# A change to a kernel

A Trainium2 kernel in raw Bass. Each change is traced through the code before it is run; then its result is given, and at the end why.

## The inputs

The reference program's inputs, by name, type and shape:

~~~text
L0_attn_x: float32 [4, 1024, 256]
L0_attn_mask: bool [512, 512]
L0_attn_Wq: float32 [256, 256]
L0_attn_Wk: float32 [256, 256]
L0_attn_Wv: float32 [256, 256]
L0_attn_Wout: float32 [256, 256]
L0_ffn_gate_w: float32 [10, 256]
L0_ffn_gate_b: float32 [10]
L0_ffn_expert_w: float32 [8, 256, 256]
L0_ffn_expert_b: float32 [8, 256]
L1_attn_Wq: float32 [256, 256]
L1_attn_Wk: float32 [16, 256]
L1_attn_Wv: float32 [16, 256]
L1_ffn_w_freq_real: float32 [256, 256]
L1_ffn_w_freq_imag: float32 [256, 256]
L1_ffn_bias: float32 [256]
~~~

## The kernel

This version passes the check below. Parts that the changes do not touch are left out, as marked.

~~~python
from contextlib import ExitStack
import numpy as np
import concourse.bass as bass
from concourse import mybir
F32 = mybir.dt.float32
BF16 = mybir.dt.bfloat16
U32 = mybir.dt.uint32
ALU = mybir.AluOpType
ACT = mybir.ActivationFunctionType
AX = mybir.AxisListType
P = 128
B, S, D, H = 4, 1024, 256, 16
DH = D // H
KC = D // P
TILES = B * S // P
CHUNK = 4
CHUNKS = TILES // CHUNK
CT = CHUNK * P
HG = 4
GROUPS = B * H // HG
GF = HG * DH
HALVES = 2 * GROUPS
HQ = S // 2
KT = S // P
# ... lines 25 to 29 left out
VW = 32
EXPERTS, NULLS = 8, 2
GATES = EXPERTS + NULLS
EPS = 1e-5
SCALE = DH ** -0.5
SCRATCH = 9216
def ge(engine, semaphore, value):
    if isinstance(value, int) and value <= 0:
        return
    engine.wait_ge(semaphore, value)
def ge_bare(engine, semaphore, value):
# ... lines 41 to 47 stand in the diff
    def then(self, instruction, bare=False):
        instruction.then_inc(self.semaphore, 1)
        self.count += 1
        (ge_bare if bare else ge)(self.engine, self.semaphore, self.base + self.count)
def chunk_loop(engine, body, first, last=CHUNKS - 1, chain=None, per_chunk=0):
    lead, loops = 1, (CHUNKS - 4) // 2
    for c in range(first, lead):
        body(0, c)
    before = chain.count if chain else 0
    with engine.Fori(0, loops) as J:
        if chain:
            chain.base, chain.count = J * (2 * per_chunk), before
        body(J, lead)
        body(J, lead + 1)
        assert not chain or chain.count == before + 2 * per_chunk, (chain.count, before)
    if chain:
        chain.base = (loops - 1) * 2 * per_chunk
    for c in range(lead + 2 * loops, last + 1):
        body(0, c)
def on(J, u, by=0):
    return not isinstance(J, int) or 0 <= u + by < CHUNKS
class Memory:
    def __init__(self, nc, ctx):
        def sb(name, shape, dt=F32):
            return ctx.enter_context(nc.sbuf_tensor(name, shape, dt))
# ... lines 73 to 75 left out
        self.mean = sb("mean_first", [P, TILES])
        self.rstd = sb("rstd_first", [P, TILES])
# ... lines 78 to 80 left out
        self.scratch = sb("scratch", [P, SCRATCH])
# ... lines 82 to 93 left out
        self.bias = sb("bias_sb", [1, D])
# ... lines 95 to 97 left out
        self.minus_half = sb("minus_half", [P, CHUNK])
        self.minus_one = sb("minus_one", [P, CHUNK])
        self.ones = sb("ones_row", [1, P])
        self.psum = ctx.enter_context(nc.psum_tensor("psum", [P, 8, 512], F32))
class Loads:
    def __init__(self, nc, ctx):
        def sem(name):
            return ctx.enter_context(nc.semaphore(name))
# ... lines 106 to 111 left out
def setup(nc, m, io, loads):
    with ExitStack() as ctx:
        block = ctx.enter_context(nc.Block())
        @block.sync
        def _(sp):
            for c in range(2):
                load_x(sp, m, io, c, loads.x_first[c])
# ... lines 119 to 125 left out
        def _(dve):
            dve.memset(m.eps[:, :], EPS)
            dve.memset(m.minus_half[:, :], -0.5)
            dve.memset(m.minus_one[:, :], -1.0)
            dve.memset(m.ones[:, :], 1.0)
def load_x(sp, m, io, c, semaphore):
    x_view = io["x"].rearrange("(t p) d -> p t d", p=P)
    sp.dma_start(m.x[:, c * CHUNK:(c + 1) * CHUNK, :], x_view[:, c * CHUNK:(c + 1) * CHUNK, :]).then_inc(semaphore, 16)
def load_later_weights(sp, m, io, loads):
    for dst, name in zip(dft_views(m), ("dft_cos", "dft_sin", "dft_minus_cos", "w_real", "w_imag")):
        sp.dma_start(dst, chunked(io[name])).then_inc(loads.dft, 16)
        loads.n_dft += 16
    rest = [(m.gate_b[:, :], io["gate_b"]), (m.bias[:, :], io["bias"]),
# ... lines 139 to 143 left out
    for dst, src in rest:
        sp.dma_start(dst, src).then_inc(loads.rest, 16)
        loads.n_rest += 16
class Stacks:
    EARLY_HALVES, EARLY_GROUPS = 3, 2
    def __init__(self, nc, ctx, m, layer, q_dram, k_dram):
        self.m, self.shared, self.q_dram, self.k_dram = m, layer == 1, q_dram, k_dram
        self.q_loaded = [ctx.enter_context(nc.semaphore(f"q_loaded{i}_{layer}")) for i in range(4)]
        self.k_loaded = [ctx.enter_context(nc.semaphore(f"k_loaded{i}_{layer}")) for i in range(2)]
    def of_group(self, dram, g):
        b, hg = g // (GROUPS // B), g % (GROUPS // B)
        return dram[bass.ds(b, 1), :, bass.ds(hg * GF, GF), :].rearrange("o s (h d) t -> d (o s) h t", h=HG)
    def load_q(self, sp, J, r):
        slot, qh = r % 4, r % 2
        src = self.of_group(self.q_dram, 2 * J + r // 2)[:, :, :, qh * HQ:(qh + 1) * HQ]
        for j, part in enumerate(Q_PARTS):
            sp.dma_start(self.m.q_stack[j * DH:(j + 1) * DH, slot, :, :],
                         src[:, part, :, :]).then_inc(self.q_loaded[slot], 16)
    def load_k(self, sp, J, r):
        slot = r % 2
        if self.shared:
            b = (2 * J + r) // (GROUPS // B)
            src = self.k_dram[bass.ds(b, 1), :, :, :].rearrange("o s (h d) t -> d (o s) h t", h=1)
        else:
            src = self.of_group(self.k_dram, 2 * J + r)
        for j, part in enumerate(K_PARTS):
            one = src[:, part, :, :]
            if self.shared:
                one = one.to_broadcast([DH, HG, S])
            sp.dma_start(self.m.k_stack[j * DH:(j + 1) * DH, slot, :, :], one).then_inc(self.k_loaded[slot], 16)
def dft_views(m):
    flat = m.z[:, :, :, :].rearrange("p g t n -> p (g t n)")
    W = KC * D
    return [flat[:, i * W:(i + 1) * W].rearrange("p (c n) -> p c n", c=KC) for i in range(7)]
def projection(nc, m, layer, stacks, io, loads=None):
# ... lines 179 to 184 left out
    with ExitStack() as ctx:
        def sem(name):
            return ctx.enter_context(nc.semaphore(f"{name}_{layer}"))
        stats_ready, rstd_ready, xln_ready = sem("stats_ready"), sem("rstd_ready"), sem("xln_ready")
        xt_full, xt_ready = sem("xt_full"), sem("xt_ready")
# ... lines 190 to 195 left out
        stored = [sem("q_stored"), sem("k_stored")]
# ... lines 197 to 199 left out
        W = CHUNK * D
        xln = [cut(i * W, W).rearrange("p (t d) -> p t d", t=CHUNK) for i in range(2)]
# ... lines 202 to 206 left out
        mv = ctx.enter_context(nc.sbuf_tensor(f"mv_{layer}", [P, 2, CHUNK, 2], F32))
        var = ctx.enter_context(nc.sbuf_tensor(f"var_{layer}", [P, CHUNK], F32))
        rstd = ctx.enter_context(nc.sbuf_tensor(f"rstd_{layer}", [P, 2, CHUNK], F32))
        blocks, rows = (KC, KB), (P, KR)
        banks = (Q_BANK, K_BANK)
        def in_psum(i):
            return m.psum[0:rows[i], banks[i]:banks[i] + blocks[i], :]
        def at(J, u):
            return 2 * J + u, u % 2, J + u // 2, u % 2
        block = ctx.enter_context(nc.Block())
        @block.sync
        def _(sp):
            def body(J, u):
# ... lines 220 to 232 stand in the diff
                    sp.wait_ge(low[i], c + 1)
                    dst = dram[bass.ds(b, 1), :, :, qh * CT:(qh + 1) * CT]
                    if i == 1 and shared:
                        sp.dma_start(dst.rearrange("o s r t -> r (o s) t"),
                                     parts[i][0:KR, :, 0, :]).then_inc(stored[i], 16)
                    else:
                        sp.dma_start(dst.rearrange("o s (c r) t -> r (o s c) t", r=P),
                                     parts[i][:, :, :, :].rearrange("p s c t -> p (s c) t")).then_inc(stored[i], 16)
            if loads:
                for c in range(2, CHUNKS):
                    load_x(sp, m, io, c, loads.x_rest)
                load_later_weights(sp, m, io, loads)
            chunk_loop(sp, body, 0)
            sp.wait_ge(stored[0], 16 * CHUNKS)
            sp.wait_ge(stored[1], 16 * CHUNKS)
            if loads:
                sp.wait_ge(loads.rest, loads.n_rest)
        @block.gpsimd
        def _(pool):
            chain = Chain(pool, pool_steps)
            def body(J, u):
# ... lines 254 to 257 left out
                chain.then(pool.tensor_tensor(var[:, :], mv[:, nxt, :, 1], m.eps[:, :], ALU.add))
                pool.tensor_tensor(rstd[:, nxt, :], var[:, :], m.minus_half[:, :], ALU.pow).then_inc(rstd_ready, 1)
            chunk_loop(pool, body, -2, chain=chain, per_chunk=1)
# ... lines 261 to 267 left out
        def _(dve):
            chain = Chain(dve, dve_steps)
            def body(J, u):
                c = 2 * J + u
                if on(J, u, 1):
                    nxt = (u + 1) % 2
                    dve.wait_ge(rstd_ready, c + 2)
                    ge(dve, xt_ready, c)
                    for t in range(CHUNK):
                        ins = dve.tensor_scalar(xln[nxt][:, t, :], m.x[:, bass.ds((c + 1) * CHUNK + t, 1), :],
                                                mv[:, nxt, t, 0:1], rstd[:, nxt, t:t + 1], ALU.subtract, ALU.mult)
                    ins.then_inc(xln_ready, 1)
                    if not shared:
                        dve.tensor_copy(m.mean[:, bass.ds((c + 1) * CHUNK, CHUNK)], mv[:, nxt, :, 0])
                        dve.tensor_copy(m.rstd[:, bass.ds((c + 1) * CHUNK, CHUNK)], rstd[:, nxt, :])
                if on(J, u, 2):
                    if loads and isinstance(J, int):
                        sem, n = (loads.x_first[c + 2], 16) if c + 2 < 2 else (loads.x_rest, 16 * (CHUNKS - 2))
                        dve.wait_ge(sem, n)
                    if loads and not isinstance(J, int):
                        dve.wait_ge(loads.x_rest, 16 * (CHUNKS - 2))
                    for t in range(CHUNK):
                        ins = dve.bn_stats(bn[:, t, :], m.x[:, bass.ds((c + 2) * CHUNK + t, 1), :])
                    chain.then(ins, bare=True)
                    for t in range(CHUNK):
                        ins = dve.bn_aggr(mv[:, u % 2, t, :], bn[:, t, :])
# ... lines 294 to 296 left out
                for i in range(2):
                    r = slice(0, rows[i])
                    dve.wait_ge(high[i], c + 1)
                    dve.tensor_tensor(rests[i][r, 0:blocks[i], :], in_psum(i), parts[i][r, 0, 0:blocks[i], :],
                                      ALU.subtract).then_inc(rest[i], 1)
                    dve.wait_ge(middle[i], c + 1)
                    dve.tensor_tensor(parts[i][r, 2, 0:blocks[i], :], rests[i][r, 0:blocks[i], :],
                                      parts[i][r, 1, 0:blocks[i], :], ALU.subtract).then_inc(low[i], 1)
            chunk_loop(dve, body, -2, chain=chain, per_chunk=1)
        @block.scalar
        def _(act):
            def take_high(i, c):
                act.wait_ge(full[i], c + 1)
                ge(act, stored[i], 16 * c)
# ... lines 311 to 316 left out
            def body(J, u):
# ... lines 318 to 322 left out
                if on(J, u, 1):
                    act.wait_ge(xt_full, c + 2)
                    ge(act, v_full, c)
# ... lines 326 to 331 left out
                if shared:
                    dst = m.v[:, bass.ds(b * (GROUPS // B), 1), qh * CHUNK:(qh + 1) * CHUNK, 0:DH]
                    act.copy(dst.rearrange("p o t n -> p (o t) n"), v_new[:, :, 0:DH]).then_inc(v_copied, 1)
                    return
                for hg in range(GROUPS // B):
                    dst = m.v[:, bass.ds(b * (GROUPS // B) + hg, 1), qh * CHUNK:(qh + 1) * CHUNK, :]
                    ins = act.copy(dst.rearrange("p o t n -> p (o t) n"), v_new[:, :, hg * GF:(hg + 1) * GF])
                ins.then_inc(v_copied, 1)
            chunk_loop(act, body, -1)
        @block.tensor
        def _(pe):
            def body(J, u):
                c, par, _, _ = at(J, u)
                nxt = (u + 1) % 2
                if on(J, u):
                    pe.wait_ge(xt_ready, c + 1)
                    for i, w in enumerate((wq, wk)):
                        ge(pe, rest[i], c)
# ... lines 350 to 355 left out
                if on(J, u, 1):
                    pe.wait_ge(xln_ready, c + 2)
                    ge(pe, xt_ready, c + 1)
                    for t in range(CHUNK):
                        for k in range(KC):
                            ins = pe.transpose(m.psum[:, XT_BANK + k, t * P:(t + 1) * P],
                                               xln[nxt][:, t, k * P:(k + 1) * P], m.ident[:, :])
                    ins.then_inc(xt_full, 1)
                if not on(J, u):
                    return
                ge(pe, v_copied, c)
# ... lines 367 to 374 left out
            chunk_loop(pe, body, -1)
def attention(nc, m, layer, stacks, loads=None):
    shared = layer == 1
    S_BANK, ST_BANK, ST_BANKS, PV_BANK = 0, 4, 3, 7
    P_SLOTS = 4
    UNITS = HG * QT
    with ExitStack() as ctx:
        def sem(name):
            return ctx.enter_context(nc.semaphore(f"{name}_{layer}"))
# ... lines 384 to 415 left out
        def fold_copies(act):
            for i, (dst, scale) in enumerate(((a_t, 1.0 / D), (nb_t, 1.0 / D), (m.fold[:, :, :], 1.0))):
                act.wait_ge(transforms, i + 1)
                act.activation(dst, m.psum[:, FOLD_BANKS[i], :].rearrange("p (c n) -> p c n", c=KC), ACT.Copy,
                               scale=scale).then_inc(scaled if i < 2 else folded, 1)
# ... lines 421 to 442 left out
        def loop(engine, period, chain=None, per_period=0):
            for n in range(FIRST, LOOP_FROM):
                period(0, n)
            before = chain.count if chain else 0
            with engine.Fori(0, LOOPS) as J:
                if chain:
                    chain.base, chain.count = J * (PER * per_period), before
                for r in range(LOOP_FROM, LOOP_FROM + PER):
                    period(J, r)
                assert not chain or chain.count == before + PER * per_period
            if chain:
                chain.base = (LOOPS - 1) * PER * per_period
            for n in range(LOOP_FROM + PER * LOOPS, LAST + 1):
                period(0, n)
# ... lines 457 to 464 left out
        def _(sp):
            def period(J, r):
# ... lines 467 to 469 left out
                if not static or stacks.EARLY_HALVES <= n + 3 < HALVES:
                    stacks.load_q(sp, J, r + 3)
                if r % 2 == 0 and (not static or (n >= 2 and n // 2 + 1 < GROUPS)):
                    stacks.load_k(sp, J, r // 2 + 1)
                if not static or 0 <= n + 1 < HALVES:
                    nxt = (r + 1) % 2
                    sp.wait_ge(parts_ready, n + 2)
                    for s in range(PARTS):
                        dst = m.q_stack[ROWS + s:ROWS + s + 1, (r + 1) % 4, :, :]
                        sp.dma_start(dst.rearrange("o h (t q) -> o (h t) q", q=P),
                                     max_parts[:, nxt, s, :]).then_inc(max_loaded[nxt], 16)
            loop(sp, period)
        @block.gpsimd
        def _(pool):
            def v_copy(J, r):
                ge(pool, pv_done, (2 * J + r - 1) * 2 * KT)
                if shared:
                    b = (2 * J + r) // (GROUPS // B)
                    src = m.v[:, bass.ds(b * (GROUPS // B), 1), :, 0:DH].rearrange("p o t (h d) -> p (o t) h d", h=1)
                    src = src.to_broadcast([P, KT, HG, DH])
                else:
                    src = m.v[:, bass.ds(2 * J + r, 1), :, :].rearrange("p o t (h d) -> p (o t) h d", h=HG)
                pool.tensor_copy(m.v_group[:, r % 2, :, :, 0:DH], src).then_inc(v_ready, 1)
# ... lines 493 to 498 left out
        def _(pe):
            def item(J, r, kind, unit, index, slot, half_r, last_unit_in_front=False):
                ge(pe, item_done, index if kind == "max" and last_unit_in_front else index - 1)
# ... lines 502 to 519 left out
            def pv(J, r, s):
                n = PER * J + r
                pe.wait_ge(exp_done, n * (KT * HG) + HG * (s + 1))
                if s == 0:
                    pe.wait_ge(v_ready, n // 2 + 1 if isinstance(J, int) else 2 * J + r // 2 + 1)
                    ge(pe, zt_ready, n)
# ... lines 526 to 530 left out
            def st(J, r, s, h):
# ... lines 532 to 537 left out
                last = i - ST_BANKS if i >= ST_BANKS else {0: -2, 1: -1, 2: -3}[i]
                ge(pe, exp_done, n * (KT * HG) + last + 1)
# ... lines 540 to 568 left out
            loop(pe, period)
        @block.scalar
        def _(act):
            if loads:
                fold_copies(act)
            def take_out(J, r):
                n = PER * J + r
                act.wait_ge(pv_done, n * KT)
                if not (isinstance(J, int) and n - 3 < 0):
                    act.wait_ge(item_done, start_of(J, r) - 2 * FULL + out_item(LOOP_FROM) + 1
                                if not isinstance(J, int) else starts[n - 2] + out_item(n - 2) + 1)
                act.copy(zt[(r - 1) % 2], m.psum[:, PV_BANK, :]).then_inc(zt_ready, 1)
            def period(J, r):
# ... lines 582 to 586 left out
                for s in range(KT):
                    ge(act, pv_done, n * KT + s - P_SLOTS + 1)
                    for h in range(HG):
                        i = s * HG + h
                        act.wait_ge(st_full, n * (KT * HG) + i + 1)
                        act.activation(probs[s % P_SLOTS][:, h, :], m.psum[:, ST_BANK + i % ST_BANKS, :], ACT.Exp,
                                       scale=SCALE).then_inc(exp_done, 1)
                        if s == 1 and h == 0 and r - 1 >= 0:
                            take_out(J, r)
            loop(act, period)
        @block.vector
        def _(dve):
            chain = Chain(dve, dve_steps)
            def period(J, r):
                for s, kind, unit, index, slot in ring(J, r):
# ... lines 602 to 607 left out
                    elif kind == "max":
                        par = (r + 1) % 2
                        n = PER * J + r
                        ge(dve, max_loaded[par], 48 * (2 * J + (r + 1) // 2))
                        row = banks[0:UNITS, 0, 0:P]
                        chain.then(dve.tensor_copy(max_parts[:, par, 0, :], row))
                        ins = dve.tensor_tensor(max_rest[:, :], row, max_parts[:, par, 0, :], ALU.subtract)
                        ins.then_inc(item_done, 1)
                        dve.wait_ge(item_done, index + 1)
                        chain.then(dve.tensor_copy(max_parts[:, par, 1, :], max_rest[:, :]))
                        dve.tensor_tensor(max_parts[:, par, 2, :], max_rest[:, :], max_parts[:, par, 1, :],
                                          ALU.subtract).then_inc(parts_ready, 1)
                    else:
                        sums = banks[:, 0, :].rearrange("p (g w) -> p g w", w=VW)
                        par = (r - 1) % 2
                        chain.then(dve.reciprocal(inverse[:, par, :], sums[:, :, DH]))
                        qh = (r - 1) % 2
                        g = 2 * J + (r - 1) // 2
                        dst = m.z[:, bass.ds(g, 1), qh * QT:(qh + 1) * QT, :].rearrange(
                            "p o t (h d) -> p (o t h) d", d=DH)
                        inv = inverse[:, par, :].rearrange("p (g o) -> p g o", o=1).to_broadcast([P, UNITS, DH])
                        dve.tensor_tensor(dst, sums[:, :, 0:DH], inv, ALU.mult).then_inc(item_done, 1)
            loop(dve, period, chain, 3)
def mixture(nc, m):
    ZT_BANK, U_BANK, XT_BANK, GATE_BANK, E_BANK = 0, 1, 2, 3, 4
    PAIRS = TILES // 2
    SETS = EXPERTS // 2
    W = 2 * D
    GATE_STEP = 16
    with ExitStack() as ctx:
        def sem(name):
            return ctx.enter_context(nc.semaphore(f"mix_{name}"))
        zs_ready, zt_full, zt_ready, u_full, u_ready = (
            sem("zs_ready"), sem("zt_full"), sem("zt_ready"), sem("u_full"), sem("u_ready"))
        u_stats, u_rstd, x1_stats, x1_rstd = sem("u_stats"), sem("u_rstd"), sem("x1_stats"), sem("x1_rstd")
        xln_ready, xt_full, xt_ready = sem("xln_ready"), sem("xt_full"), sem("xt_ready")
        gate_full, shifted, exps_ready, weights_ready = (
# ... lines 645 to 651 stand in the diff
            return m.scratch[:, start * W:(start + 1) * W].rearrange("p (t d) -> p t d", t=2)
        def by_chunk(start):
# ... lines 654 to 667 stand in the diff
        index, real, kept, share = (sb(name, [P, 2, 2]) for name in ("index", "real", "kept", "share"))
        total = sb("total", [P, 2])
        picks = sb("picks", [P, 2, 2, EXPERTS])
        weights = sb("weights", [P, 2, 2, EXPERTS])
        wt = sb("wt", [EXPERTS, 2, 2, P])
        def over(ap, n):
            return ap.rearrange("p (a o) -> p a o", o=1).to_broadcast([ap.shape[0], ap.shape[1], n])
        def loop(engine, body, chain=None, per_pair=0):
            first, lead, loops = -3, 2, (PAIRS - 6) // 2
            for p in range(first, lead):
                body(0, p)
            before = chain.count if chain else 0
            with engine.Fori(lead // 2, lead // 2 + loops) as J:
                if chain:
                    chain.base, chain.count = (J - lead // 2) * (2 * per_pair), before
                body(J, 0)
                body(J, 1)
                assert not chain or chain.count == before + 2 * per_pair, (chain.count, before)
            if chain:
                chain.base = (loops - 1) * 2 * per_pair
            for p in range(lead + 2 * loops, PAIRS + 1):
                body(0, p)
        def on(J, r, by):
            return not isinstance(J, int) or 0 <= r + by < PAIRS
        block = ctx.enter_context(nc.Block())
        @block.gpsimd
        def _(pool):
# ... lines 695 to 702 stand in the diff
                    take_rstd(1, y_stats, y_rstd, p)
                if on(J, r, 3):
                    pair = p + 3
                    b, qt = pair // (KT // 2), pair % (KT // 2) * 2
                    ge(pool, zt_full, pair - 1)
                    for t in range(2):
                        src = m.z[:, bass.ds(b * (GROUPS // B), GROUPS // B), bass.ds(qt + t, 1), :]
                        ins = pool.tensor_copy(zs[(r + 3) % 2][:, t, :].rearrange("p (g n) -> p g n", g=GROUPS // B),
                                               src.rearrange("p g o n -> p g (o n)"))
                    ins.then_inc(zs_ready, 1)
# ... lines 713 to 719 stand in the diff
                for s in sets:
                    use = 2 * SETS * p + SETS * t + s
                    ge(pe, set_read, use - SETS + 1)
                    for half in range(2):
                        for k in range(KC):
                            ins = pe.matmul(m.psum[:, E_BANK + s, half * D:(half + 1) * D], xt[par][:, k, t, :],
                                            m.expert_w[:, k, 2 * s + half, :], start=(k == 0), stop=(k == KC - 1))
                    ins.then_inc(set_full, 1)
            def turn(bank, src):
                for k in range(KC):
                    for t in range(2):
                        ins = pe.transpose(m.psum[:, bank, (2 * k + t) * P:(2 * k + t + 1) * P],
                                           src[:, t, k * P:(k + 1) * P], m.ident[:, :])
                return ins
            def body(J, r):
                p, par, nxt = 2 * J + r, r % 2, (r + 1) % 2
                if on(J, r, 1):
                    pe.wait_ge(xln_ready, p + 2)
                    ge(pe, bias_ready, p + 1)
                    turn(XT_BANK, xln[nxt]).then_inc(xt_full, 1)
                if on(J, r, 2):
                    pe.wait_ge(zs_ready, p + 3)
                    ge(pe, zt_ready, p + 2)
# ... lines 743 to 745 left out
                if on(J, r, 1):
                    pe.wait_ge(xt_ready, p + 2)
                    ge(pe, wt_ready, p + 1)
# ... lines 749 to 753 left out
                if on(J, r, 2):
                    pe.wait_ge(zt_ready, p + 3)
                    ge(pe, u_ready, p + 2)
# ... lines 757 to 771 left out
                    experts(p, par, 1, range(2, 3))
                if on(J, r, 1):
                    pe.wait_ge(wt_ready, p + 2)
                    for t in range(2):
                        ins = pe.matmul(m.psum[:, XT_BANK, t * D:(t + 1) * D], wt[:, nxt, t, :], m.expert_b[:, :],
                                        start=True, stop=True)
                    ins.then_inc(bias_full, 1)
                if on(J, r, 0):
                    experts(p, par, 1, range(3, SETS))
            loop(pe, body)
        @block.scalar
# ... lines 783 to 790 stand in the diff
                    act.copy(flat(xt[nxt]), m.psum[:, XT_BANK, :]).then_inc(xt_ready, 1)
                if on(J, r, 2):
                    act.wait_ge(zt_full, p + 3)
                    ge(act, u_full, p + 1)
                    act.copy(flat(zt[par]), m.psum[:, ZT_BANK, :]).then_inc(zt_ready, 1)
# ... lines 796 to 808 stand in the diff
            chain = Chain(dve, dve_steps)
            step = chain.then
            def x_pair(pair):
                return m.x[:, bass.ds(2 * pair, 2), :]
            def statistics(k, src, done):
                dve.bn_stats(bn[k][:, 0, :], src(0))
# ... lines 815 to 825 stand in the diff
                gate_b = m.gate_b[:, :].rearrange("p (o n) -> p o n", o=1).to_broadcast([P, 2, GATES])
                step(dve.tensor_tensor(logits[:, :, :], new, gate_b, ALU.add), bare=True)
                dve.max(top_logits[:, 0, :], logits[:, 0, :])
                step(dve.max(top_logits[:, 1, :], logits[:, 1, :]))
                dve.tensor_tensor(logits[:, :, :], logits[:, :, :], over(top_logits[:, :, 0], GATES),
                                  ALU.subtract).then_inc(shifted, 1)
            def gate_weights(p, nxt):
                dve.wait_ge(exps_ready, p + 2)
                step(dve.tensor_reduce(exps_sum[:, :], exps[:, :, :], AX.X, ALU.add))
                step(dve.reciprocal(inverse[:, :], exps_sum[:, :]))
                step(dve.tensor_tensor(gates[:, :, :], exps[:, :, :], over(inverse[:, :], GATES), ALU.mult), bare=True)
                dve.max(top[:, 0, :], gates[:, 0, :])
                step(dve.max(top[:, 1, :], gates[:, 1, :]), bare=True)
                dve.max_index(where[:, 0, :], top[:, 0, :], gates[:, 0, :])
                step(dve.max_index(where[:, 1, :], top[:, 1, :], gates[:, 1, :]))
                step(dve.tensor_copy(index[:, :, :], where[:, :, 0:2]))
                step(dve.tensor_scalar(real[:, :, :], index[:, :, :], float(EXPERTS), None, ALU.is_lt))
                step(dve.tensor_tensor(kept[:, :, :], top[:, :, 0:2], real[:, :, :], ALU.mult))
                step(dve.tensor_reduce(total[:, :], kept[:, :, :], AX.X, ALU.add))
                step(dve.scalar_tensor_tensor(out=total[:, :], in0=total[:, :], scalar=0.0, in1=total[:, :],
                                              op0=ALU.is_equal, op1=ALU.add))
                step(dve.reciprocal(inverse[:, :], total[:, :]))
                step(dve.tensor_tensor(share[:, :, :], kept[:, :, :], over(inverse[:, :], 2), ALU.mult))
                picks_flat = picks[:, :, :, :].rearrange("p t j e -> p (t j) e")
                experts = m.index[:, :].rearrange("p (o e) -> p o e", o=1).to_broadcast([P, 4, EXPERTS])
                step(dve.tensor_tensor(picks_flat, experts, over(index[:, :, :].rearrange("p t j -> p (t j)"), EXPERTS),
                                       ALU.is_equal))
                step(dve.tensor_tensor(picks_flat, picks_flat, over(share[:, :, :].rearrange("p t j -> p (t j)"), EXPERTS),
                                       ALU.mult))
                dve.tensor_tensor(weights[:, nxt, :, :], picks[:, :, 0, :], picks[:, :, 1, :],
                                  ALU.add).then_inc(weights_ready, 1)
            def add_experts(p, par, t, sets):
                for s in sets:
                    use = 2 * SETS * p + SETS * t + s
                    if s == 0 and t == 0:
                        dve.wait_ge(weights_ready, p + 1)
                        dve.wait_ge(bias_ready, p + 1)
                        ge(dve, y_stats, p)
# ... lines 864 to 866 left out
                        dve.wait_ge(even_added, use)
                    start = y_bias[par] if s == 0 else even
                    dve.scalar_tensor_tensor(out=even[:, t, :], in0=bank[:, 0:D], scalar=weights[:, par, t, 2 * s:2 * s + 1],
                                             in1=start[:, t, :], op0=ALU.mult, op1=ALU.add).then_inc(even_added, 1)
                    w = weights[:, par, t, 2 * s + 1:2 * s + 2]
                    if s == 0:
                        ins = dve.tensor_scalar(odd[:, t, :], bank[:, D:], w, None, ALU.mult)
                    else:
                        dve.wait_ge(set_read, use)
                        ins = dve.scalar_tensor_tensor(out=odd[:, t, :], in0=bank[:, D:], scalar=w, in1=odd[:, t, :],
                                                       op0=ALU.mult, op1=ALU.add)
# ... lines 878 to 897 stand in the diff
                    dve.wait_ge(first_normal, p + 3)
                    dve.wait_ge(u_full, p + 3)
                    new = m.psum[:, U_BANK, :].rearrange("p (t d) -> p t d", t=2)
                    dve.tensor_tensor(u, new, first_ln, ALU.add).then_inc(u_ready, 1)
                    ge_bare(dve, u_ready, p + 3)
                    statistics(0, lambda t: u[:, t, :], u_stats)
                if now:
                    add_experts(p, par, 0, range(2, 3))
                if on(J, r, 1):
                    gate_weights(p, nxt)
# ... lines 908 to 930 stand in the diff
        def sem(name):
            return ctx.enter_context(nc.semaphore(f"spec_{name}"))
        z_stats, z_rstd, x_stats, x_rstd, y_stats, y_rstd = (
            sem("z_stats"), sem("z_rstd"), sem("x_stats"), sem("x_rstd"), sem("y_stats"), sem("y_rstd"))
        z_normal, x_added, xln_ready, xt_full, xt_ready, y_full, y_normal = (
            sem("z_normal"), sem("x_added"), sem("xln_ready"), sem("xt_full"), sem("xt_ready"), sem("y_full"),
            sem("y_normal"))
        res_ready = sem("res_ready")
        stored = [sem(f"stored{i}") for i in range(2)]
        dve_steps, pool_steps = sem("dve_steps"), sem("pool_steps")
        W = CHUNK * D
        def tiles(i):
            return m.scratch[:, i * W:(i + 1) * W].rearrange("p (t d) -> p t d", t=CHUNK)
        xln, zn, yn, res = tiles(0), tiles(1), [tiles(2), tiles(3)], [tiles(4), tiles(5)]
        xt = [m.scratch[:, (6 + i) * W:(7 + i) * W].rearrange("p (c t) -> p c t", c=KC) for i in range(2)]
        def sb(name, shape):
            return ctx.enter_context(nc.sbuf_tensor(f"spec_{name}", shape, F32))
        bn = [sb(f"bn{i}", [P, CHUNK, 6]) for i in range(3)]
        mv = [sb(f"mv{i}", [P, 2, CHUNK, 2]) for i in range(3)]
        var = [sb(f"var{i}", [P, CHUNK]) for i in range(3)]
        minus_mean = [sb(f"minus_mean{i}", [P, CHUNK]) for i in range(3)]
        rstd = [sb(f"rstd{i}", [P, 2, CHUNK]) for i in range(3)]
        shift = [sb(f"shift{i}", [P, 2, CHUNK]) for i in range(3)]
        FIRST, LAST = -3, CHUNKS
        block = ctx.enter_context(nc.Block())
        @block.gpsimd
        def _(pool):
            chain = Chain(pool, pool_steps)
            def take_rstd(k, par, stats, ready, count):
                pool.wait_ge(stats, count)
                ge(pool, ready, count - 1)
                pool.tensor_tensor(minus_mean[k][:, :], mv[k][:, par, :, 0], m.minus_one[:, :], ALU.mult)
                chain.then(pool.tensor_tensor(var[k][:, :], mv[k][:, par, :, 1], m.eps[:, :], ALU.add))
                chain.then(pool.tensor_tensor(rstd[k][:, par, :], var[k][:, :], m.minus_half[:, :], ALU.pow))
                pool.tensor_tensor(shift[k][:, par, :], minus_mean[k][:, :], rstd[k][:, par, :],
                                   ALU.mult).then_inc(ready, 1)
            def body(J, u):
# ... lines 968 to 972 left out
                if on(J, u, 0):
                    take_rstd(2, u % 2, y_stats, y_rstd, c + 1)
                if on(J, u, -1):
                    old = (u + 1) % 2
                    pool.wait_ge(y_normal, c)
                    ge(pool, stored[old], 16 * (J + (u - 1) // 2))
                    pool.tensor_tensor(res[old], m.x[:, bass.ds((c - 1) * CHUNK, CHUNK), :], yn[old],
                                       ALU.add).then_inc(res_ready, 1)
            chunk_loop(pool, body, FIRST, LAST, chain, 6)
        @block.tensor
        def _(pe):
            def body(J, u):
                c = 2 * J + u
                if on(J, u):
                    pe.wait_ge(xt_ready, c + 1)
                    ge(pe, y_normal, c - 1)
                    for t in range(CHUNK):
# ... lines 990 to 993 left out
                        ins = pe.matmul(dst, m.ones[:, :], m.bias[:, :], start=False, stop=True)
                    ins.then_inc(y_full, 1)
                if on(J, u, 1):
                    pe.wait_ge(xln_ready, c + 2)
                    ge(pe, xt_ready, c + 1)
                    for t in range(CHUNK):
                        for k in range(KC):
                            ins = pe.transpose(m.psum[:, XT_BANK + k, t * P:(t + 1) * P],
                                               xln[:, t, k * P:(k + 1) * P], m.ident[:, :])
                    ins.then_inc(xt_full, 1)
            chunk_loop(pe, body, FIRST, LAST)
        @block.scalar
        def _(act):
            def normalise(k, par, out, src):
                for t in range(CHUNK):
                    ins = act.activation(out(t), src(t), ACT.Identity, scale=rstd[k][:, par, t:t + 1],
                                         bias=shift[k][:, par, t:t + 1])
                return ins
            def by_group(ap):
                return ap.rearrange("p (g n) -> p g n", g=GROUPS // B)
            def body(J, u):
                c = 2 * J + u
                if on(J, u, 1):
                    act.wait_ge(x_rstd, c + 2)
                    ge(act, xt_full, c + 1)
                    normalise(1, (u + 1) % 2, lambda t: xln[:, t, :],
                              lambda t: m.x[:, bass.ds((c + 1) * CHUNK + t, 1), :].rearrange("p o d -> p (o d)")
                              ).then_inc(xln_ready, 1)
                if on(J, u, 3):
                    b, qt = J + (u + 3) // 2, (u + 3) % 2 * CHUNK
                    act.wait_ge(z_rstd, c + 4)
                    ge(act, x_added, c + 3)
                    normalise(0, (u + 1) % 2, lambda t: by_group(zn[:, t, :]),
                              lambda t: m.z[:, bass.ds(b * (GROUPS // B), GROUPS // B), qt + t, :]
                              ).then_inc(z_normal, 1)
                if on(J, u, 1):
                    act.wait_ge(xt_full, c + 2)
                    ge(act, y_full, c)
                    act.copy(xt[(u + 1) % 2], m.psum[:, XT_BANK:XT_BANK + 2, :]).then_inc(xt_ready, 1)
                if on(J, u, 0):
                    act.wait_ge(y_rstd, c + 1)
                    ge(act, res_ready, c - 1)
                    bank = Y_BANK + 2 * (u % 2)
                    normalise(2, u % 2, lambda t: yn[u % 2][:, t, :],
                              lambda t: m.psum[:, bank + t // 2, (t % 2) * D:(t % 2 + 1) * D]).then_inc(y_normal, 1)
            chunk_loop(act, body, FIRST, LAST)
        @block.vector
        def _(dve):
            chain = Chain(dve, dve_steps)
            def statistics(k, par, src, done):
                for t in range(CHUNK):
                    ins = dve.bn_stats(bn[k][:, t, :], src(t))
                chain.then(ins, bare=True)
                for t in range(CHUNK):
                    ins = dve.bn_aggr(mv[k][:, par, t, :], bn[k][:, t, :])
                ins.then_inc(done, 1)
            def body(J, u):
                c = 2 * J + u
                if on(J, u, 2):
                    dve.wait_ge(z_normal, c + 3)
                    x_chunk = m.x[:, bass.ds((c + 2) * CHUNK, CHUNK), :]
                    dve.tensor_tensor(x_chunk, x_chunk, zn, ALU.add).then_inc(x_added, 1)
                    ge_bare(dve, x_added, c + 3)
                    statistics(1, u % 2, lambda t: m.x[:, bass.ds((c + 2) * CHUNK + t, 1), :], x_stats)
                if on(J, u, 3):
                    b, qt = J + (u + 3) // 2, (u + 3) % 2 * CHUNK
                    statistics(0, (u + 1) % 2,
                               lambda t: m.z[:, bass.ds(b * (GROUPS // B), GROUPS // B), qt + t, :], z_stats)
                if on(J, u, 0):
                    bank = Y_BANK + 2 * (u % 2)
                    if not on(J, u, 2):
                        ge(dve, y_stats, c)
                    ge_bare(dve, y_full, c + 1)
                    statistics(2, u % 2, lambda t: m.psum[:, bank + t // 2, (t % 2) * D:(t % 2 + 1) * D], y_stats)
            chunk_loop(dve, body, FIRST, LAST, chain, 3)
        @block.sync
        def _(sp):
            out_view = out.rearrange("(c t p) d -> c p t d", p=P, t=CHUNK)
            def body(J, u):
# ... lines 1073 to 1075 left out
                sp.wait_ge(res_ready, c)
                sp.dma_start(out_view[bass.ds(c - 1, 1), :, :, :].rearrange("o p t d -> p (o t) d"),
                             res[old]).then_inc(stored[old], 16)
            chunk_loop(sp, body, FIRST, LAST)
            for i in range(2):
                sp.wait_ge(stored[i], 16 * CHUNKS // 2)
def build(nc, io, out):
    q_dram = [nc.dram_tensor(f"q_parts{i}", [B, PARTS, D, S], BF16).ap() for i in range(2)]
    k_dram = [nc.dram_tensor("k_parts0", [B, PARTS, D, S], BF16).ap(),
# ... lines 1085 to 1131 left out
~~~

## The check

Each version is built for the chip and then run in the instruction-level simulator with its race detector on. The run must end, and the outputs must be finite and agree with the reference within bounds. A version can fail by a data race, a semaphore race, a deadlock, NaN or inf, wrong values, a read of memory that it has not written, or a refusal by the build. The simulator fills memory that was never written with NaN and refuses most reads of bytes that still belong to an earlier tile.

## Change 1, to the kernel above

~~~diff
--- before.py
+++ after.py
@@ -41,7 +41,7 @@
     if not isinstance(value, int):
         engine.lower_val(value)
         engine.wait_ge(semaphore, 1)
-    engine.wait_ge(semaphore, value)
+    ge(engine, semaphore, value)
 class Chain:
     def __init__(self, engine, semaphore):
         self.engine, self.semaphore, self.base, self.count = engine, semaphore, 0, 0
@@ -220,13 +220,13 @@
                 if not on(J, u):
                     return
                 c, _, b, qh = at(J, u)
-                if isinstance(c, int) and c == CHUNKS - 2:
+                if isinstance(c, int) and c == CHUNKS - 3:
                     for i in range(2):
-                        sp.wait_ge(stored[i], 16 * (CHUNKS - 2))
+                        sp.wait_ge(stored[i], 16 * (CHUNKS - 3))
                     stacks.load_q(sp, 0, 0)
                     for g in range(stacks.EARLY_GROUPS):
                         stacks.load_k(sp, 0, g)
-                if isinstance(c, int) and c == CHUNKS - 1:
+                if isinstance(c, int) and c == CHUNKS - 2:
                     for half in range(1, stacks.EARLY_HALVES):
                         stacks.load_q(sp, 0, half)
                 for i, dram in enumerate((stacks.q_dram, stacks.k_dram)):
@@ -645,7 +645,8 @@
             sem("gate_full"), sem("shifted"), sem("exps_ready"), sem("weights_ready"))
         wt_full, wt_ready, bias_full, bias_ready = sem("wt_full"), sem("wt_ready"), sem("bias_full"), sem("bias_ready")
         set_full, set_read, even_added = sem("set_full"), sem("set_read"), sem("even_added")
-        first_normal = sem("first_normal")
+        first_shift, first_normal, u_normal, u_added, y_normal, y_added = (
+            sem("first_shift"), sem("first_normal"), sem("u_normal"), sem("u_added"), sem("y_normal"), sem("y_added"))
         y_stats, y_rstd = sem("y_stats"), sem("y_rstd")
         dve_steps, pool_steps = sem("dve_steps"), sem("pool_steps")
         def by_tile(start):
@@ -654,14 +655,16 @@
             return m.scratch[:, start * W:(start + 1) * W].rearrange("p (c t q) -> p c t q", c=KC, t=2)
         zs, xln = [by_tile(0), by_tile(1)], [by_tile(2), by_tile(3)]
         zt, xt = [by_chunk(4), by_chunk(5)], [by_chunk(6), by_chunk(7)]
-        u, normal, first_ln, even, odd, y = (by_tile(i) for i in range(8, 14))
-        y_bias = [by_tile(14), by_tile(15)]
+        u, un, first_ln, even, odd, y = (by_tile(i) for i in range(8, 14))
+        y_bias, yn = [by_tile(14), by_tile(15)], by_tile(16)
         def sb(name, shape, dt=F32):
             return ctx.enter_context(nc.sbuf_tensor(f"mix_{name}", shape, dt))
         bn = [sb(f"bn{i}", [P, 2, 6]) for i in range(3)]
         mv = [sb(f"mv{i}", [P, 2, 2]) for i in range(3)]
         var = [sb(f"var{i}", [P, 2]) for i in range(3)]
         rstd = [sb(f"rstd{i}", [P, 2]) for i in range(3)]
+        minus_mean = [sb(f"minus_mean{i}", [P, 2]) for i in range(3)]
+        shift = [sb(f"shift{i}", [P, 2]) for i in range(3)]
         logits, top_logits = sb("logits", [P, 2, GATES]), sb("top_logits", [P, 2, 8])
         exps, exps_sum, inverse = sb("exps", [P, 2, GATES]), sb("exps_sum", [P, 2]), sb("inverse", [P, 2])
         gates, top, where = sb("gates", [P, 2, GATES]), sb("top", [P, 2, 8]), sb("where", [P, 2, 8], U32)
@@ -695,8 +698,11 @@
             chain = Chain(pool, pool_steps)
             def take_rstd(k, stats, ready, count):
                 pool.wait_ge(stats, count)
+                ge(pool, ready, count - 1)
+                pool.tensor_tensor(minus_mean[k][:, :], mv[k][:, :, 0], m.minus_one[:, 0:2], ALU.mult)
                 chain.then(pool.tensor_tensor(var[k][:, :], mv[k][:, :, 1], m.eps[:, 0:2], ALU.add))
-                pool.tensor_tensor(rstd[k][:, :], var[k][:, :], m.minus_half[:, 0:2], ALU.pow).then_inc(ready, 1)
+                chain.then(pool.tensor_tensor(rstd[k][:, :], var[k][:, :], m.minus_half[:, 0:2], ALU.pow))
+                pool.tensor_tensor(shift[k][:, :], minus_mean[k][:, :], rstd[k][:, :], ALU.mult).then_inc(ready, 1)
             def body(J, r):
                 p = 2 * J + r
                 if on(J, r, -1):
@@ -713,7 +719,11 @@
                 if on(J, r, 2):
                     take_rstd(0, u_stats, u_rstd, p + 3)
                     take_rstd(2, x1_stats, x1_rstd, p + 3)
-            loop(pool, body, chain, 3)
+                if on(J, r, -1):
+                    pool.wait_ge(y_normal, p)
+                    last = m.x[:, bass.ds(2 * (p - 1), 2), :]
+                    pool.tensor_tensor(last, last, yn, ALU.add).then_inc(y_added, 1)
+            loop(pool, body, chain, 6)
         @block.tensor
         def _(pe):
             def experts(p, par, t, sets):
@@ -783,8 +793,26 @@
         def _(act):
             def flat(ap):
                 return ap.rearrange("p a b c -> p (a b c)") if len(ap.shape) == 4 else ap.rearrange("p a b -> p (a b)")
+            def normalise(k, out, src):
+                for t in range(2):
+                    ins = act.activation(out[:, t, :], src(t), ACT.Identity, scale=rstd[k][:, t:t + 1],
+                                         bias=shift[k][:, t:t + 1])
+                return ins
+            def x_tile(tile):
+                return m.x[:, bass.ds(tile, 1), :].rearrange("p o d -> p (o d)")
             def body(J, r):
                 p, par, nxt = 2 * J + r, r % 2, (r + 1) % 2
+                if on(J, r, 2):
+                    ge_bare(act, u_ready, p + 2)
+                    for t in range(2):
+                        tile = 2 * p + 4 + t
+                        ins = act.activation(first_ln[:, t, :], x_tile(tile), ACT.Identity,
+                                             scale=m.rstd[:, bass.ds(tile, 1)], bias=m.mean[:, bass.ds(tile, 1)])
+                    ins.then_inc(first_normal, 1)
+                if on(J, r, -1):
+                    act.wait_ge(y_rstd, p)
+                    ge(act, y_added, p - 1)
+                    normalise(1, yn, lambda t: y[:, t, :]).then_inc(y_normal, 1)
                 if on(J, r, 1):
                     act.wait_ge(xt_full, p + 2)
                     ge(act, set_full, 2 * SETS * p)
@@ -796,13 +824,24 @@
                 if on(J, r, 1):
                     act.wait_ge(shifted, p + 2)
                     act.activation(exps[:, :, :], logits[:, :, :], ACT.Exp).then_inc(exps_ready, 1)
+                if on(J, r, 2):
+                    act.wait_ge(u_rstd, p + 3)
+                    ge(act, u_added, p + 2)
+                    normalise(0, un, lambda t: u[:, t, :]).then_inc(u_normal, 1)
+                if on(J, r, 1):
                     act.wait_ge(wt_full, p + 2)
                     ge(act, bias_full, p)
                     act.copy(wt[:, nxt, :, :].rearrange("e t q -> e (t q)"),
                              m.psum[0:EXPERTS, GATE_BANK, P:3 * P]).then_inc(wt_ready, 1)
+                if on(J, r, 2):
+                    ge_bare(act, x1_rstd, p + 3)
+                    ge(act, xt_full, p + 1)
+                    normalise(2, xln[par], lambda t: x_tile(2 * p + 4 + t)).then_inc(xln_ready, 1)
+                if on(J, r, 1):
                     act.wait_ge(bias_full, p + 2)
                     ge(act, set_read, 2 * SETS * p)
                     act.copy(flat(y_bias[nxt]), m.psum[:, XT_BANK, :]).then_inc(bias_ready, 1)
+            act.wait_ge(first_shift, 1)
             loop(act, body)
         @block.vector
         def _(dve):
@@ -815,11 +854,6 @@
                 step(dve.bn_stats(bn[k][:, 1, :], src(1)), bare=True)
                 dve.bn_aggr(mv[k][:, 0, :], bn[k][:, 0, :])
                 dve.bn_aggr(mv[k][:, 1, :], bn[k][:, 1, :]).then_inc(done, 1)
-            def normalise(k, out, src):
-                for t in range(2):
-                    ins = dve.tensor_scalar(out[:, t, :], src(t), mv[k][:, t, 0:1], rstd[k][:, t:t + 1],
-                                            ALU.subtract, ALU.mult)
-                return ins
             def gate_logits(p):
                 dve.wait_ge(gate_full, p + 2)
                 new = m.psum[:, GATE_BANK, 0:2 * GATE_STEP].rearrange("p (t n) -> p t n", t=2)[:, :, 0:GATES]
@@ -878,20 +912,9 @@
                     ins.then_inc(set_read, 1)
             def body(J, r):
                 p, par, nxt = 2 * J + r, r % 2, (r + 1) % 2
-                now, ahead, last = on(J, r, 0), on(J, r, 2), on(J, r, -1)
-                if ahead:
-                    for t in range(2):
-                        tile = 2 * p + 4 + t
-                        ins = dve.tensor_scalar(first_ln[:, t, :], m.x[:, bass.ds(tile, 1), :],
-                                                m.mean[:, bass.ds(tile, 1)], m.rstd[:, bass.ds(tile, 1)],
-                                                ALU.subtract, ALU.mult)
-                    ins.then_inc(first_normal, 1)
+                now, ahead = on(J, r, 0), on(J, r, 2)
                 if now:
                     add_experts(p, par, 0, range(0, 2))
-                if last:
-                    dve.wait_ge(y_rstd, p)
-                    step(normalise(1, normal, lambda t: y[:, t, :]))
-                    step(dve.tensor_tensor(x_pair(p - 1), x_pair(p - 1), normal, ALU.add))
                 if on(J, r, 1):
                     gate_logits(p)
                 if ahead:
@@ -908,23 +931,21 @@
                 if now:
                     add_experts(p, par, 0, range(3, SETS))
                 if ahead:
-                    dve.wait_ge(u_rstd, p + 3)
-                    step(normalise(0, normal, lambda t: u[:, t, :]))
-                    step(dve.tensor_tensor(x_pair(p + 2), x_pair(p + 2), normal, ALU.add), bare=True)
+                    dve.wait_ge(u_normal, p + 3)
+                    dve.tensor_tensor(x_pair(p + 2), x_pair(p + 2), un, ALU.add).then_inc(u_added, 1)
+                    ge_bare(dve, u_added, p + 3)
                     statistics(2, lambda t: m.x[:, bass.ds(2 * p + 4 + t, 1), :], x1_stats)
                 if now:
                     add_experts(p, par, 1, range(0, 2))
-                if ahead:
-                    dve.wait_ge(x1_rstd, p + 3)
-                    ge(dve, xt_full, p + 1)
-                    normalise(2, xln[par], lambda t: m.x[:, bass.ds(2 * p + 4 + t, 1), :]).then_inc(xln_ready, 1)
                 if now:
                     add_experts(p, par, 1, range(2, SETS))
                     dve.wait_ge(set_read, 2 * SETS * (p + 1))
                     dve.wait_ge(even_added, 2 * SETS * (p + 1))
                     step(dve.tensor_tensor(y, even, odd, ALU.add), bare=True)
                     statistics(1, lambda t: y[:, t, :], y_stats)
-            loop(dve, body, chain, 24)
+            dve.scalar_tensor_tensor(out=m.mean[:, :], in0=m.mean[:, :], scalar=-1.0, in1=m.rstd[:, :],
+                                     op0=ALU.mult, op1=ALU.mult).then_inc(first_shift, 1)
+            loop(dve, body, chain, 20)
 def spectral(nc, m, out):
     XT_BANK, Y_BANK = 0, 4
     with ExitStack() as ctx:
~~~

### Trace

1. Hunks in order.
- `ge_bare`: the final wait goes through `ge`, which skips integers <= 0.
- Projection sync: early q/k loads move from chunk 6 to 5, waiting for 16*5; the later q halves move from 7 to 6.
- Mixture semaphores: `first_shift`, `u_normal`, `u_added`, `y_normal`, `y_added` added.
- Scratch: `normal` becomes `un`, and `yn` is tile 16. New `minus_mean` and `shift`, three [P,2] each.
- Pool: `take_rstd` also makes `shift`. Pool adds `yn` into x; chain 3 to 6.
- Scalar: takes over all four normalisations.
- Vector: loses them and the waits on `y_rstd`, `u_rstd`, `x1_rstd`; `m.mean` is rewritten as minus mean times rstd; chain 24 to 20.

2. `ge_bare(act, u_ready, p + 2)` at p=-2 has value 0, which `ge` drops. At p=-1 it is 1. In the loop a register value still gets its lowering and the wait for 1, then the wait for the value. Nothing positive is skipped.

3. Projection loads. CHUNKS=8 and `loops`=2, so chunk 0 is static, 1..4 are in the loop, and 5, 6, 7 are static. `isinstance(c, int)` therefore holds at 5. Five stores have been issued per `stored[i]`, totalling 80, and the wait asks for 16*5=80, so all five have landed. Early halves 0, 1, 2 are groups 0, 0, 1, and the k groups are 0 and 1. With GROUPS//B=4 all lie in batch 0, written by chunks 0 and 1. Chunk 6 then loads halves 1 and 2 under the same earlier wait. The stores of chunks 5..7 go to batches 2 and 3. This closes.

4. Space. W=512, so `by_tile(16)` is columns 8192..8703, below SCRATCH=9216. The small tensors hold 48 bytes of data per partition.

5. Chain counts. Pool calls `take_rstd` three times with two `chain.then` each, giving 6. Vector loses two steps in `last` and two in the u part, so 24-4=20. Both match.

6. Is `minus_mean` complete when `shift` reads it? Pool issues minus_mean, then var with a wait, then rstd with a wait. Each core finishes its share of one instruction before starting the next, as the Trainium skill's GPSIMD page states, so var's completion on all cores covers minus_mean. The next overwrite waits for `ready` at count-1. Closed.

7. `first_shift`. Vector computes (mean * -1) * rstd over [P,32] in SBUF, and scalar waits for 1 before its loop. Scale rstd with bias -mean*rstd gives (x-mean)*rstd. `first_ln` is overwritten after `u_ready` p+2, meaning pairs up to p+1 were consumed. The scalar read of x pair p+2 precedes `u_normal` p+3 on its queue, which vector awaits before adding into x. Closed.

8. u path, body p. Vector writes u for pair p+2 and counts `u_stats`; pool gives `u_rstd` p+3; scalar waits for it and for `u_added` p+2, writes `un`, and counts `u_normal` p+3; vector waits p+3 and adds. The next u write comes after that wait, so `u`, `rstd[0]`, `shift[0]` and `mv[0]` are protected. For k=2, the next `x1_stats` follows `u_normal` p+4, which scalar issues after normalise(2) of body p. The strict FIFO of ScalarE carries that order. `xln[par]` waits for `xt_full` p+1, which covers the transposes of pair p.

9. Deadlock? In body p scalar runs first_ln, y_normal, xt, zt, exps, un, wt, xln, y_bias. `y_normal` p needs `y_rstd` p from the start of pool's body and `y_added` p-1 from pool's previous body. `u_rstd` needs u, which needs `first_normal` p+3, already issued. `wt_full` needs `gate_weights`, which vector reaches before waiting on `u_normal`. The printed edges show no cycle.

10. `yn` and x pair p-1. Scalar writes `yn` after `y_added` p-1; pool reads it after `y_normal` p. Scalar's earlier reads of x pair p-1 ran in body p-3, ahead of `y_normal` p on its queue, and vector's reads there precede `x1_rstd` p, for which scalar waited in that body. Closed.

11. Single buffer `y`. Vector writes it with `step(dve.tensor_tensor(y, even, odd, ALU.add), bare=True)` at the end of body p. Scalar reads the previous pair's `y` in body p through `normalise(1, yn, lambda t: y[:, t, :])`. Previously vector read `y` itself after `dve.wait_ge(y_rstd, p)`. What orders scalar's read before vector's overwrite now?
- Middle, p=5: vector waits `u_normal` 8, which scalar issues after `y_normal` 5 in the same body. Ordered.
- p=14: `ahead` is false (p+2=16), but `gate_weights` waits `exps_ready` 16, issued in scalar's body 14 after `y_normal` 14. Ordered.
- p=15: `on(J, r, 1)` and `on(J, r, 2)` are both false. Scalar's whole body is the read of `y` for pair 14, after `y_rstd` 15, counting `y_normal` to 15. Vector runs only `add_experts`, the `y` write and `statistics(1, ...)`. Its printed waits are `weights_ready` 16 (own), `bias_ready` 16 (scalar's body 14), `y_stats` 15 (own), and `set_read` and `even_added` (own).

12. Could another engine carry an edge at p=15? Scalar's only increment in body 15 is `y_normal`. Its only waiter is pool, which answers with `y_added`; that is waited on only by scalar in body 16. The omitted lines in `add_experts` and the tensor body are unchanged, and mixture had neither semaphore before, so they cannot wait on these. No edge reaches vector.

13. The same body exposes `mv[1]`. Pool reads it for pair 14 after `y_stats` 15, while vector's `statistics(1, ...)` writes it for pair 15. The removed `y_rstd` wait ordered this, and no printed vector wait replaces it. For p<=14 the edges of step 11 cover it, because `y_normal` follows `y_rstd`.

14. In time, vector has eight expert sets to process before overwriting `y`, so the values would probably be right. The accesses are still unordered, because a delayed scalar or pool could read pair 15's data.

15. Ranking. The `y` write against scalar's read in body 15 is unordered on every schedule, with `mv[1]` beside it. Space, counts, arithmetic and deadlock closed. The remaining uncertainty is register-indexed scale and bias operands on the activation, on which the Trainium skill does not say. The forecast is a data race in the last pair of the mixture.

Verdict before the run: it fails with a data race (chance of passing: 12 in 100).

### Result

The version failed with a data race.

~~~text
RaceCondition: Single-core race (core 0)
WRITE(scratch) without proper synchronization with prior op READ(scratch) which is Activation instruction #1340, but this WRITE is only synchronized with Activation instructions through #1339.
Prior Instruction I-5765 : ACT Activation wait:S[mix_y_added]>=14 out=[dt.float32@scratch_set+8192:[[9216, 128], [1, 256]]] in=[dt.float32@scratch_set+6656:[[9216, 128], [1, 256]], dt.float32@mix_shift1_set:[[2, 128], [1, 1]], dt.float32@mix_rstd1_set:[[2, 128], [1, 1]], 0] func=ActivationFunctionType.Identity 
Current Instruction I-6807 : DVE TensorTensor wait:S[mix_even_added]>=128 out=[dt.float32@scratch_set+6656:[[9216, 128], [1, 512]]] in=[dt.float32@scratch_set+5632:[[9216, 128], [1, 512]], dt.float32@scratch_set+6144:[[9216, 128], [1, 512]]] op=AluOpType.add  update:S[mix_dve_steps]++1
~~~

## Trying a fix

Step 11 found it, with step 13 for `mv[1]`. Activation I-5765 waits `mix_y_added` >= 14 and reads `y` at scratch column 6656 (13*512) in body 15. TensorTensor I-6807 waits `mix_even_added` >= 128 = 8*16, so it overwrites `y` in body 15. Vector needs `y_normal` p.

~~~diff
--- before.py
+++ after.py
@@ -942,4 +942,5 @@
                     dve.wait_ge(set_read, 2 * SETS * (p + 1))
                     dve.wait_ge(even_added, 2 * SETS * (p + 1))
+                    ge(dve, y_normal, p)
                     step(dve.tensor_tensor(y, even, odd, ALU.add), bare=True)
                     statistics(1, lambda t: y[:, t, :], y_stats)
~~~

Scalar raises `y_normal` to p after reading pair p-1's `y`, and after `y_rstd` p, so the wait orders both the `y` write and the `mv[1]` write. At p=0 `ge` drops it. Scalar's count needs only `y_stats` p, `y_added` p-1 and earlier u work, so no cycle appears. Chain counts and space stay the same. A different fault hidden in the last bodies or later in the kernel is the remaining risk. Chance of passing: 88 in 100.

The patched version passed the check.

The pass confirms that the wait orders the `y` write; it is no chip run. The patch cures the fault and gives up no part of the change. Up to p=14 the wait repeats an order that held. The forecast's "needs only" is false: scalar's body p-1 stands in front too, with waits such as `act.wait_ge(bias_full, p + 2)`. None needs vector's `y` write of body p.

## Why change 1 failed

The rule, from the message, is that a write needs a synchronised path from the earlier read. Before the change vector read `y` itself, with a `step` wait, before it overwrote it. On a chip the engines run in parallel and synchronise only through semaphores, as the Trainium skill's architecture page says, so a late scalar could read pair 15's values.

The trace in hindsight. The forecast was right. Step 11 decided it by running the last bodies by hand and finding that p=15 alone lacks an edge, and step 12 closed the detours. It leaned on left-out but unchanged lines, soundly, since those semaphores were new to the mixture. Step 13's second fault is real by the code but not named by the message. The patched version does not have it, because `y_normal` 15 follows `y_rstd` 15, which follows pool's reads of `mv[1]`. On step 15's doubt, the Trainium skill's ScalarE page allows per-partition pointer operands for scale and bias; the pass settles the register-indexed form for the build and simulator only.

To carry over. When a read of a single buffer moves to another engine, check that the buffer's next writer is ordered after the new reader, directly or through other waits, and run the last iterations, where waits under look-ahead conditions that ordered it by accident drop out.
